# A change to a kernel

A Trainium2 kernel in raw Bass. Each change is traced through the code before it is run; then its result is given, and at the end why.

## The inputs

The reference program's inputs, by name, type and shape:

~~~text
L0_attn_x: float32 [2, 2048, 128]
L0_attn_a_param: float32 [128]
L0_attn_w_in: float32 [8, 16, 16]
L0_attn_w_a: float32 [8, 16, 16]
L0_ffn_proj: float32 [128, 16]
L0_ffn_C1: float32 [16, 64]
L0_ffn_Win1: float32 [129, 64]
L0_ffn_Wout1: float32 [512, 64]
L0_ffn_C2: float32 [16, 64]
L0_ffn_Win2: float32 [513, 64]
L0_ffn_Wout2: float32 [128, 64]
L1_attn_in_proj_weight: float32 [384, 128]
L1_attn_in_proj_bias: float32 [384]
L1_attn_out_w: float32 [128, 128]
L1_attn_out_b: float32 [128]
L1_ffn_sim_matrix: float32 [128, 16]
L1_ffn_gates: float32 [16]
L1_ffn_q_proj: float32 [16, 128, 64]
L1_ffn_k_proj: float32 [16, 128, 64]
L1_ffn_v_proj: float32 [16, 128, 64]
L1_ffn_o_proj: float32 [16, 64, 128]
~~~

## The kernel

This version passes the check below. Parts that the changes do not touch are left out, as marked.

~~~python
from contextlib import ExitStack, contextmanager
import numpy as np
import concourse.bass as bass
from concourse import mybir
STAGES = 6
B, T, D = 2, 2048, 128
P = 128
TILES = B * T // P
ROW_TILES = T // P
CT = 4
CHUNK = CT * P
CHUNKS = TILES // CT
E, R, O = 16, 64, 512
OC = O // P
BANK = 512
LN_EPS = 1e-5
# ... lines 17 to 32 left out
REP = (0, 0, 1, 0, 0, 1)
# ... lines 34 to 39 left out
AX = mybir.AxisListType
def after(c):
    return c + (1 + HEAD)
def free(c):
    return c + (1 + HEAD - 2)
# ... lines 45 to 48 left out
def schedule():
    order = []
    for a in range(PAIRS + 1):
# ... lines 52 to 56 left out
        half = len(rest) // 2
# ... lines 58 to 71 left out
class Steps:
    def __init__(self, engine, semaphore):
        self.engine, self.semaphore, self.base, self.n = engine, semaphore, 0, 0
    def did(self, instruction):
        instruction.then_inc(self.semaphore, 1)
        self.n += 1
    def settle(self):
        self.engine.wait_ge(self.semaphore, self.base + self.n)
    @contextmanager
    def loop(self, start, end, per):
        outer = self.base + self.n
        with self.engine.Fori(start, end) as i:
            self.base, self.n = (i - start) * per + outer, 0
            yield i
            assert self.n == per, f"{self.n} steps in a body of {per}"
        self.base, self.n = outer + (end - start) * per, 0
def program(nc, x_in, out, w):
    ctx = ExitStack()
    with ctx:
# ... lines 91 to 93 left out
        def sem(name, stage=None):
            name = name if stage is None else f"{KIND[stage]}_{name}"
            if name not in sems:
                sems[name] = ctx.enter_context(nc.semaphore(name))
            return sems[name]
        X = sb("X", [P, TILES, D])
# ... lines 100 to 108 left out
        k_row, inv_k, seg = wt["k_row"], wt["inv_k"], wt["seg"]
# ... lines 110 to 121 left out
        mean = sb("mean", [P, TILES])
        rstd = sb("rstd", [P, TILES])
        var = sb("var", [P, TILES])
        st_a = sb("st_a", [P, TILES])
        st_b = sb("st_b", [P, TILES])
        inv_norm = sb("inv_norm", [P, TILES])
        xn = sb("xn", [P, 2, CT, D])
        gate = sb("gate", [P, TILES, E])
# ... lines 130 to 139 left out
        xt = room_sb("xt", [P, 2, CHUNK])
# ... lines 141 to 145 left out
        lg = room_sb("lg", [P, TILES, E])
        srt = room_sb("srt", [P, TILES, E])
        e1 = room_sb("e1", [P, TILES, E])
        e2 = room_sb("e2", [P, TILES, E])
        e3 = room_sb("e3", [P, TILES, E])
        e4 = room_sb("e4", [P, TILES, E])
# ... lines 152 to 211 left out
        def over_e(a):
            return a.unsqueeze(2).broadcast_to([P, a.shape[1], E])
# ... lines 214 to 219 left out
        def _(sp):
# ... lines 221 to 232 left out
            sp.dma_start(out.rearrange("b (j p) d -> p (b j) d", p=P), X[:, :, :]).then_inc(stored, 16)
            sp.wait_ge(stored, 16)
        @block.gpsimd
        def _(pool):
# ... lines 237 to 248 left out
            def normalised(s, c, par):
                C0 = counted(s)[0]
                pool.wait_ge(sem("xt_done", s), free(C0 + c))
                nc.gpsimd.tensor_tensor(xn[:, par], X[:, bass.ds(CT * c, CT), :],
                                        mean[:, bass.ds(CT * c, CT)].unsqueeze(2).broadcast_to([P, CT, D]),
                                        ALU.subtract).then_inc(sem("xn_mid", s), 1)
                pool.wait_ge(sem("xn_mid", s), after(C0 + c))
                nc.gpsimd.tensor_tensor(xn[:, par], xn[:, par],
                                        rstd[:, bass.ds(CT * c, CT)].unsqueeze(2).broadcast_to([P, CT, D]),
                                        ALU.mult).then_inc(sem("xn_ready", s), 1)
            def normalise(s):
                pool.wait_ge(sem("norm_ready", s), REP[s] + 1)
                with pool.Fori(0, CHUNKS // 2) as i:
                    for par in range(2):
                        normalised(s, 2 * i + par, par)
            def ffn(s):
# ... lines 265 to 267 left out
                if s == 0:
                    pool.wait_ge(sem("wqkv_loaded"), 16)
                    own.did(nc.gpsimd.tensor_copy(wqkv_h[:, :], wqkv_f))
                    own.settle()
                    nc.gpsimd.tensor_tensor(wqkv_l[:, :], wqkv_f, wqkv_h[:, :].bitcast(F32), ALU.subtract).then_inc(sem("wqkv_split"), 1)
                own.settle()
                pool.wait_ge(sem("entmax_done", s), REP[s] + 1)
                with pool.Fori(0, CHUNKS // 2) as i:
                    for par in range(2):
                        c = 2 * i + par
                        pool.wait_ge(sem("at_done", s), free(C0 + c))
                        for at in (0, 2 * E):
                            last = nc.gpsimd.tensor_copy(a_s[:, par, :, at:at + E], gate[:, bass.ds(CT * c, CT), :])
                        last.then_inc(sem("a_ready", s), 1)
                with pool.Fori(0, CHUNKS) as c:
                    for j in range(OC - 1):
                        pool.wait_ge(sem("h_hi", s), OC * c + (OC * C0 + j + 1))
                        nc.gpsimd.tensor_tensor(h_l[:, j, :], h_s[:, j, :], h_h[:, j, :].bitcast(F32), ALU.subtract).then_inc(sem("h_lo", s), 1)
            def experts(s):
                C0, N0 = counted(s)
                pool.wait_ge(sem("norm_ready", s), REP[s] + 1)
# ... lines 289 to 292 left out
                own.settle()
                def gather(c, par, t):
                    n, q = CT * c + t, t % 2
                    pool.wait_ge(sem("prod_done", s), PROD * CT * c + (PROD * (N0 + t) + 2 * PROD))
                    own.did(nc.gpsimd.tensor_tensor(prod[:, q, 2:4, :], prod[:, q, 2:4, :], prod[:, q, 4:6, :], ALU.add))
                    own.settle()
                    pool.wait_ge(sem("acc_done", s), ACC * CT * c + (ACC * (N0 + t) + 2 * ACC))
                    own.did(nc.gpsimd.tensor_tensor(prod[:, q, 2:4, :], prod[:, q, 2:4, :], acc[:, q, :, :], ALU.add))
                    own.settle()
                    nc.gpsimd.tensor_tensor(qkv[:, bass.ds(n, 1), :].rearrange("p o d -> p (o d)"), prod[:, q, 2, :], prod[:, q, 3, :],
                                            ALU.add).then_inc(sem("qkv_done", s), 1)
                def chunk(c, par, ahead):
                    for t in range(CT):
                        gather(c, par, t)
                        if ahead and t == 1:
                            normalised(s, c + 2, par)
                with own.loop(0, CHUNKS // 2 - 1, 4 * CT) as i:
# ... lines 310 to 314 left out
                with pool.Fori(0, B) as b:
                    pool.wait_ge(sem("rw_scaled", s), REP[s] * B + b + 1)
# ... lines 317 to 322 left out
            def heads(s):
                C0, N0 = counted(s)
                pool.wait_ge(sem("late_loaded"), 16)
                pool.wait_ge(sem("norm_ready", s), REP[s] + 1)
                mean_r = mean[:, :].rearrange("p (b j) -> p b j", b=B)
                rstd_r = rstd[:, :].rearrange("p (b j) -> p b j", b=B)
                def normalised_pair(j, par):
                    pool.wait_ge(sem("xt_done", s), free(C0 + j))
                    part = X_rows[:, :, bass.ds(j, 1), :].rearrange("p b o d -> p b (o d)")
                    nc.gpsimd.tensor_tensor(xn[:, par, 0:2, :], part, mean_r[:, :, bass.ds(j, 1)].broadcast_to([P, B, D]),
                                            ALU.subtract).then_inc(sem("xn_mid", s), 1)
# ... lines 334 to 336 left out
                    nc.gpsimd.tensor_tensor(part, part, wt["b_out"][:, :].unsqueeze(1).broadcast_to([P, B, D]),
                                            ALU.add).then_inc(sem("x_biased", s), 1)
# ... lines 339 to 359 left out
        def _(pe):
# ... lines 361 to 393 left out
            def ffn(s):
# ... lines 395 to 427 left out
                pe.wait_ge(sem("cc_ready", s), REP[s] + 1)
# ... lines 429 to 467 left out
            def recurrence(s):
                C0, N0 = counted(s)
                pe.wait_ge(sem("bd_loaded"), 16 * 2 * LRU_HEADS)
                def gates(c, par, ahead):
                    if ahead:
                        ahead(c + 1, 1 - par)
                    pe.wait_ge(sem("xt_copied", s), after(C0 + c))
                    pe.wait_ge(sem("tx_done", s), free(C0 + c))
                    nc.tensor.matmul(bank(2 + par)[:, :], w_gx[:, :], xt[:, par, :], start=True, stop=True).then_inc(sem("gx_done", s), 1)
                    pe.wait_ge(sem("ta_done", s), free(C0 + c))
                    nc.tensor.matmul(bank(4 + par)[:, :], w_ga[:, :], xt[:, par, :], start=True, stop=True).then_inc(sem("ga_done", s), 1)
# ... lines 479 to 483 left out
            def experts(s):
                C0, N0 = counted(s)
                to_xt = transposes(s, lambda par, t: xn[:, par, t, :], "xn_ready", "xt_done", "xt_lo", 0, P, CT, D)
# ... lines 487 to 500 left out
                def project(c, par, t):
                    tok = slice(t * P, (t + 1) * P)
                    for g in range(E // 2):
                        bank_left(c, t, g)
                        cols = slice(g * 2 * QKV, (g + 1) * 2 * QKV)
# ... lines 506 to 509 left out
                to_xt(0, 0)
# ... lines 511 to 513 left out
                def main(c, par, ahead):
                    if ahead:
                        to_xt(c + 1, 1 - par)
                    project(c, par, 0)
                    if ahead:
# ... lines 519 to 522 left out
                with pe.Fori(0, CHUNKS // 2 - 1) as i:
# ... lines 524 to 528 left out
                with pe.Fori(0, B) as b:
                    U0, M0, A0 = (REP[s] * B + b) * len(UNITS), (REP[s] * B + b) * len(TURNS), (REP[s] * B + b) * PAIRS
                    for k in range(per_row):
# ... lines 532 to 536 left out
                            for t in range(CT):
                                last = nc.tensor.transpose(bank(2 * part + par)[:, t * P:(t + 1) * P],
                                                           qk_s[:, par, t, part].rearrange("p a d -> p (a d)"), ident[:, :])
# ... lines 540 to 546 stand in the diff
                        for k in range(k0, k1, CT):
                            n = min(CT, k1 - k)
                            dst = bank(2 * (u % 2) + (k - k0) // CT)
# ... lines 550 to 571 left out
                                    last = nc.tensor.transpose(bank(slot_bank(("turn", m)))[:, at:at + P], prob[:, i % 4, k * P:(k + 1) * P], ident[:, :])
                                    at += P
                        last.then_inc(sem("pt_done", s), 1)
# ... lines 575 to 580 stand in the diff
                        for k in (2 * g, 2 * g + 1):
                            n = 2 * P if k <= 2 * a else P
                            for m2, part in enumerate(pt[m % 3]):
# ... lines 584 to 632 left out
            def heads(s):
                C0, N0 = counted(s)
                def to_xt(j, par):
                    pe.wait_ge(sem("xn_ready", s), after(C0 + j))
                    pe.wait_ge(sem("xt_copied", s), free(C0 + j + 1))
                    for t in range(2):
                        last = nc.tensor.transpose(bank(0)[:, t * P:(t + 1) * P], xn[:, par, t, :], ident[:, :])
                    last.then_inc(sem("xt_done", s), 1)
# ... lines 641 to 691 left out
        def _(act):
# ... lines 693 to 704 left out
            def pair_loop(pairs, body):
                with act.Fori(0, pairs) as i:
                    for par in range(2):
                        body(2 * i + par, par)
            def setup():
# ... lines 710 to 712 left out
                own.settle()
                nc.scalar.activation(sp_t[:, 2:3], sp_t[:, 1:2], ACT.Ln, bias=one_col, scale=1.0).then_inc(sem("sp_ln"), 1)
                nc.scalar.activation(sim_t[:, 1, :], wt["gates"][:, :], ACT.Tanh, scale=0.5).then_inc(sem("gates_tanh"), 1)
                act.wait_ge(sem("sim_sq"), 1)
                nc.scalar.activation(sim_t[:, 0, :], bank(7)[:, 0:E], ACT.Sqrt).then_inc(sem("sim_norm"), 1)
            def norm(s):
                C0, N0 = counted(s)
                act.wait_ge(sem("var_ready", s), REP[s] + 1)
                if s in (3, 5):
                    own.did(nc.scalar.activation(st_b[:, :], st_b[:, :], ACT.Sqrt))
                nc.scalar.activation(var[:, :], var[:, :], ACT.Sqrt).then_inc(sem("sd_ready", s), 1)
# ... lines 724 to 728 left out
                    nc.scalar.activation(xt[:, par, 0:width], bank(par)[:, 0:width], ACT.Copy).then_inc(sem("xt_copied", s), 1)
                return run
            def ffn(s):
# ... lines 732 to 743 stand in the diff
                nc.scalar.activation(e4[:, :, :], e4[:, :, :], ACT.Sqrt).then_inc(sem("root_ready", s), 1)
                def high_weights(c, par):
                    act.wait_ge(sem("at_done", s), after(C0 + c))
                    act.wait_ge(sem("g_done", s), free(C0 + c))
                    nc.scalar.activation(at_r[:, par, :], bank(par)[0:4 * E, :], ACT.Copy).then_inc(sem("at_copied", s), 1)
                def second(c, par, ahead):
                    if ahead:
# ... lines 751 to 754 left out
                with act.Fori(0, CHUNKS // 2 - 1) as i:
# ... lines 756 to 760 left out
                with act.Fori(0, CHUNKS) as c:
# ... lines 762 to 764 left out
            def recurrence(s):
# ... lines 766 to 768 left out
                def gates(c, par):
                    tok = bass.ds(CHUNK * c, CHUNK)
                    act.wait_ge(sem("gx_done", s), after(C0 + c))
                    act.wait_ge(sem("bx_done", s), free(C0 + c))
                    nc.scalar.activation(tx_s[:, par, :], bank(2 + par)[:, :], ACT.Tanh, scale=0.5).then_inc(sem("tx_done", s), 1)
                    act.wait_ge(sem("ga_done", s), after(C0 + c))
                    act.wait_ge(sem("aa_done", s), free(C0 + c))
                    nc.scalar.activation(ta_s[:, par, :], bank(4 + par)[:, :], ACT.Tanh, scale=0.5).then_inc(sem("ta_done", s), 1)
                    act.wait_ge(sem("ta_done", s), after(C0 + c))
                    nc.scalar.activation(big_a[:, tok], ta_s[:, par, :], ACT.Exp, scale=c1_half[:, :], bias=c1_half[:, :])
                    nc.scalar.activation(big_b[:, tok], ta_s[:, par, :], ACT.Exp, scale=c1[:, :], bias=c1[:, :]).then_inc(sem("aa_done", s), 1)
                act.wait_ge(sem("c1_ready"), 1)
                pair_loop(CHUNKS // 2, gates)
                act.preload_act_table(ACT.Sqrt)
                act.wait_ge(sem("aa_done", s), after(C0 + CHUNKS - 1))
                def roots(c, par):
                    tok = bass.ds(CHUNK * c, CHUNK)
                    nc.scalar.activation(big_b[:, tok], big_b[:, tok], ACT.Sqrt, scale=-1.0, bias=one_col).then_inc(sem("m_done", s), 1)
                pair_loop(CHUNKS // 2, roots)
            def experts(s):
# ... lines 789 to 794 left out
                def copy(c, par):
                    act.wait_ge(sem("xt_done", s), after(C0 + c))
                    act.wait_ge(sem("y_done", s), YC * c + YC * (C0 + 1))
                    nc.scalar.activation(xt_h[:, par, :], bank(par)[:, :], ACT.Copy).then_inc(sem("xt_copied", s), 1)
# ... lines 799 to 822 left out
                with act.Fori(0, B) as b:
                    U0, M0, A0 = (REP[s] * B + b) * len(UNITS), (REP[s] * B + b) * len(TURNS), (REP[s] * B + b) * PAIRS
                    act.wait_ge(sem("qkv_done", s), after(N0 + TILES - 1))
                    nc.scalar.activation(v_s[:, :, 0:HD], qkv[:, bass.ds(ROW_TILES * b, ROW_TILES), 2 * HD:QKV], ACT.Copy).then_inc(sem("v_hi", s), 1)
# ... lines 827 to 831 left out
                    def probabilities(u):
                        i, k0, k1 = UNITS[u]
                        if k0 == 0:
                            act.wait_ge(sem("max_ready", s), after(N0 + ROW_TILES * b + i))
# ... lines 836 to 876 left out
            def heads(s):
# ... lines 878 to 880 left out
                def to_xt(j, par):
                    act.wait_ge(sem("xt_done", s), after(C0 + j))
                    act.wait_ge(sem("hq_done", s), free(C0 + j))
                    nc.scalar.activation(xt[:, par, 0:2 * P], bank(0)[:, 0:2 * P], ACT.Copy).then_inc(sem("xt_copied", s), 1)
# ... lines 885 to 922 left out
        def _(dve):
# ... lines 924 to 937 left out
            def then(instruction):
                own.did(instruction)
                own.settle()
            def pair_loop(pairs, per, body):
                with own.loop(0, pairs, 2 * per) as i:
                    for par in range(2):
                        body(2 * i + par, par)
            def setup():
# ... lines 946 to 963 left out
                v.tensor_tensor(sim_l[:, :], simn[:, :], sim_h[:, :].bitcast(F32), ALU.subtract).then_inc(sem("sim_ready"), 1)
# ... lines 965 to 971 left out
            def norm(s):
# ... lines 973 to 983 left out
                v.tensor_scalar(var[:, :], st_a[:, :], LN_EPS, None, ALU.add).then_inc(sem("var_ready", s), 1)
                dve.wait_ge(sem("sd_ready", s), REP[s] + 1)
                v.reciprocal(rstd[:, :], var[:, :]).then_inc(sem("norm_ready", s), 1)
                if s in (3, 5):
                    dve.wait_ge(sem("norm_ready", s), REP[s] + 1)
                    then(v.tensor_tensor(st_b[:, :], st_b[:, :], rstd[:, :], ALU.mult))
                    then(v.tensor_scalar(st_b[:, :], st_b[:, :], 1e-12, None, ALU.max))
                    then(v.reciprocal(inv_norm[:, :], st_b[:, :]))
            def add_to_x(s, c, par, source, scale, tiles=CT):
                C0 = counted(s)[0]
                part = X[:, bass.ds(tiles * c, tiles), :].rearrange("p t d -> p (t d)")
                v.scalar_tensor_tensor(part, source, scale, part, ALU.mult, ALU.add).then_inc(sem("x_added", s), 1)
                dve.wait_ge(sem("x_added", s), after(C0 + c))
                for t in range(tiles):
                    own.did(v.bn_stats(stats[:, bass.ds(tiles * c + t, 1), :].rearrange("p o k -> p (o k)"),
                                       X[:, bass.ds(tiles * c + t, 1), :].rearrange("p o d -> p (o d)")))
            def ffn(s):
                C0, N0 = counted(s)
                then(v.tensor_copy(cc_h[:, :], wt["c12"]))
                v.tensor_tensor(cc_l[:, :], wt["c12"], cc_h[:, :].bitcast(F32), ALU.subtract).then_inc(sem("cc_ready", s), 1)
                norm(s)
                def sort(c, par):
                    some = slice(0, CT * E)
                    dve.wait_ge(sem("lg_done", s), after(C0 + c))
                    own.did(v.tensor_copy(lg[:, bass.ds(CT * c, CT), :], bank(2 + par)[:, some].rearrange("p (t e) -> p t e", t=CT)))
                    for t in range(CT):
                        own.did(v.max(srt_s[:, par, t, 0:8], bank(2 + par)[:, t * E:(t + 1) * E]))
                    own.settle()
                    carry_wait(dve)
                    for t in range(CT):
                        last = v.match_replace(rest_s[:, t, :], srt_s[:, par, t, 0:8], bank(2 + par)[:, t * E:(t + 1) * E], -3e38)
                    last.then_inc(sem("lg_copied", s), 1)
                    dve.wait_ge(sem("lg_copied", s), after(C0 + c))
                    carry_wait(dve)
                    for t in range(CT):
                        own.did(v.max(srt_s[:, par, t, 8:16], rest_s[:, t, :]))
                    own.settle()
                    own.did(v.tensor_copy(srt[:, bass.ds(CT * c, CT), :], srt_s[:, par]))
                    own.settle()
                pair_loop(CHUNKS // 2, 10, sort)
                flat = "p t e -> p (t e)"
                ks = k_row[:, :].unsqueeze(1).broadcast_to([P, TILES, E])
                iks = inv_k[:, :].unsqueeze(1).broadcast_to([P, TILES, E])
                then(v.reduce_sum(mean[:, :], lg[:, :, :], AX.X))
                then(v.tensor_scalar(mean[:, :], mean[:, :], 1.0 / E, None, ALU.mult))
                own.did(v.tensor_tensor(srt[:, :, :], srt[:, :, :], over_e(mean[:, :]), ALU.subtract))
                then(v.tensor_tensor(lg[:, :, :], lg[:, :, :], over_e(mean[:, :]), ALU.subtract))
                then(v.tensor_tensor(e1[:, :, :], lg[:, :, :], lg[:, :, :], ALU.mult))
                then(v.reduce_sum(st_a[:, :], e1[:, :, :], AX.X))
                v.tensor_scalar(st_a[:, :], st_a[:, :], 1.0 / E, LN_EPS, ALU.mult, ALU.add).then_inc(sem("lv_ready", s), 1)
                dve.wait_ge(sem("ls_ready", s), REP[s] + 1)
                then(v.reciprocal(st_a[:, :], st_a[:, :]))
                then(v.tensor_scalar(st_a[:, :], st_a[:, :], 0.5, None, ALU.mult))
                own.did(v.tensor_tensor(srt[:, :, :], srt[:, :, :], over_e(st_a[:, :]), ALU.mult))
                then(v.tensor_tensor(lg[:, :, :], lg[:, :, :], over_e(st_a[:, :]), ALU.mult))
                own.did(v.tensor_copy(st_b[:, :], srt[:, :, 0]))
                own.settle()
                own.did(v.tensor_tensor(lg[:, :, :], lg[:, :, :], over_e(st_b[:, :]), ALU.subtract))
                then(v.tensor_tensor(srt[:, :, :], srt[:, :, :], over_e(st_b[:, :]), ALU.subtract))
                own.did(v.tensor_tensor_scan(e1[:, :, :].rearrange(flat), seg[:, :], srt[:, :, :].rearrange(flat), 0.0, ALU.mult, ALU.add))
                then(v.tensor_tensor(e2[:, :, :], srt[:, :, :], srt[:, :, :], ALU.mult))
                own.did(v.tensor_tensor(e1[:, :, :], e1[:, :, :], iks, ALU.mult))
                then(v.tensor_tensor_scan(e3[:, :, :].rearrange(flat), seg[:, :], e2[:, :, :].rearrange(flat), 0.0, ALU.mult, ALU.add))
                own.did(v.tensor_tensor(e3[:, :, :], e3[:, :, :], iks, ALU.mult))
                then(v.tensor_tensor(e4[:, :, :], e1[:, :, :], e1[:, :, :], ALU.mult))
                then(v.tensor_tensor(e4[:, :, :], e3[:, :, :], e4[:, :, :], ALU.subtract))
                then(v.tensor_tensor(e4[:, :, :], e4[:, :, :], ks, ALU.mult))
                then(v.tensor_scalar(e4[:, :, :], e4[:, :, :], -1.0, 1.0, ALU.mult, ALU.add))
                then(v.tensor_tensor(e4[:, :, :], e4[:, :, :], iks, ALU.mult))
                v.tensor_scalar(e4[:, :, :], e4[:, :, :], 0.0, None, ALU.max).then_inc(sem("delta_ready", s), 1)
                dve.wait_ge(sem("root_ready", s), REP[s] + 1)
                then(v.tensor_tensor(e1[:, :, :], e1[:, :, :], e4[:, :, :], ALU.subtract))
                then(v.tensor_tensor(e2[:, :, :], e1[:, :, :], srt[:, :, :], ALU.is_le))
                then(v.reduce_sum(st_a[:, :], e2[:, :, :], AX.X))
                then(v.tensor_tensor(e2[:, :, :], ks, over_e(st_a[:, :]), ALU.is_equal))
                then(v.tensor_tensor(e2[:, :, :], e2[:, :, :], e1[:, :, :], ALU.mult))
                then(v.reduce_sum(st_b[:, :], e2[:, :, :], AX.X))
                then(v.tensor_tensor(lg[:, :, :], lg[:, :, :], over_e(st_b[:, :]), ALU.subtract))
                then(v.tensor_scalar(lg[:, :, :], lg[:, :, :], 0.0, None, ALU.max))
                v.tensor_tensor(gate[:, :, :], lg[:, :, :], lg[:, :, :], ALU.mult).then_inc(sem("entmax_done", s), 1)
                def first(c, par):
                    tok = bass.ds(CHUNK * c, CHUNK)
                    dve.wait_ge(sem("g_done", s), after(C0 + c))
                    then(v.tensor_tensor(z1_s[:, par, :], bank(2 + par)[:, :], big_a[:, tok], ALU.mult))
                    then(v.tensor_copy(z1_r[:, tok], z1_s[:, par, :]))
                    v.tensor_tensor(z1_r[R:P, tok], z1_s[R:P, par, :], z1_r[R:P, tok].bitcast(F32), ALU.subtract).then_inc(sem("z1_done", s), 1)
                dve.wait_ge(sem("u_copied", s), after(C0 + CHUNKS - 1))
                def low_weights(c, par):
                    dve.wait_ge(sem("at_copied", s), after(C0 + c))
                    v.tensor_tensor(at_r[2 * E:4 * E, par, :], bank(par)[2 * E:4 * E, :], at_r[2 * E:4 * E, par, :].bitcast(F32),
                                    ALU.subtract).then_inc(sem("at_lo", s), 1)
                low_weights(0, 0)
                with own.loop(0, CHUNKS // 2 - 1, 4) as i:
                    for par in range(2):
                        low_weights(2 * i + par + 1, 1 - par)
                        first(2 * i + par, par)
                low_weights(CHUNKS - 1, 1)
                first(CHUNKS - 2, 0)
                first(CHUNKS - 1, 1)
                dve.wait_ge(sem("g2_copied", s), after(C0 + CHUNKS - 1))
                def high_part(c, j):
                    dve.wait_ge(sem("gelu_done", s), OC * c + (OC * C0 + j + 1))
                    v.tensor_copy(h_h[:, j, :], h_s[:, j, :]).then_inc(sem("h_hi", s), 1)
                    if j == OC - 1:
                        dve.wait_ge(sem("h_hi", s), OC * c + OC * (C0 + 1))
                        v.tensor_tensor(h_l[:, j, :], h_s[:, j, :], h_h[:, j, :].bitcast(F32), ALU.subtract).then_inc(sem("h_lo_last", s), 1)
                def second(c, par):
                    dve.wait_ge(sem("z2_done", s), after(C0 + c))
                    dve.wait_ge(sem("out_done", s), free(C0 + c))
                    v.scalar_tensor_tensor(z2_s[:, par, :], bank(4 + par)[:, :], wt["b2"][:, :],
                                           big_b[:, bass.ds(CHUNK * c, CHUNK)], ALU.add, ALU.mult).then_inc(sem("z2_ready", s), 1)
                def add(c, par):
                    dve.wait_ge(sem("out_done", s), after(C0 + c))
                    add_to_x(s, c, par, bank(6 + par), 0.5)
                def chunk(c, par, behind):
                    for j in range(OC):
                        high_part(c + 1, j)
                        if behind and j == 1:
                            add(c - 1, 1 - par)
# ... lines 1103 to 1106 left out
                with own.loop(0, CHUNKS // 2 - 1, 2 * CT) as i:
                    for n in (1, 2):
                        chunk(2 * i + n, n % 2, True)
                add(CHUNKS - 2, 0)
                second(CHUNKS - 1, 1)
                add(CHUNKS - 1, 1)
# ... lines 1113 to 1127 stand in the diff
                    def recur(k):
                        c, par = per_row * b + k, k % 2
                        tok = bass.ds(CHUNK * c, CHUNK)
# ... lines 1131 to 1134 left out
                        v.tensor_tensor_scan(y_s[:, par, :], big_a[:, tok], big_c[:, tok],
                                             0.0 if k == 0 else y_s[:, 1 - par, CHUNK - 1:CHUNK],
                                             ALU.mult, ALU.add).then_inc(sem("y_ready", s), 1)
                    def add(k):
                        dve.wait_ge(sem("yt_done", s), after(C0 + per_row * b + k))
                        add_to_x(s, per_row * b + k, k % 2, bank(6 + k % 2), 1.0)
                    for k in range(per_row):
                        recur(k)
                        if k:
                            add(k - 1)
                    add(per_row - 1)
            def experts(s):
                C0, N0 = counted(s)
                norm(s)
                some = slice(0, CT * E)
                flat = "p t e -> p (t e)"
                def route(c, par, step):
                    t1, t2 = m8[:, par, :, 0], m8[:, par, :, 1]
                    own.settle()
                    if step == 0:
                        dve.wait_ge(sem("lg_done", s), after(C0 + c))
                        v.tensor_tensor(gl[:, :, :], bank(2 + par)[:, some].rearrange("p (t e) -> p t e", t=CT),
                                        inv_norm[:, bass.ds(CT * c, CT)].unsqueeze(2).broadcast_to([P, CT, E]),
                                        ALU.mult).then_inc(sem("lg_copied", s), 1)
                    elif step == 1:
                        dve.wait_ge(sem("lg_copied", s), after(C0 + c))
                        own.did(v.tensor_tensor(gl[:, :, :], gl[:, :, :], sgate[:, :].unsqueeze(1).broadcast_to([P, CT, E]), ALU.subtract))
# ... lines 1162 to 1171 left out
                    elif step == 4:
                        v.tensor_tensor(ge[:, par], g1[:, :, :], over_e(gc[:, 0, :]), ALU.subtract).then_inc(sem("gd_ready", s), 1)
# ... lines 1174 to 1193 left out
                    elif step == 13:
                        v.tensor_tensor(gate_s[:, par], g3[:, :, :], over_e(gc[:, 3, :]), ALU.mult).then_inc(sem("rw_done", s), 1)
# ... lines 1196 to 1218 left out
                def low_part(c, par):
                    dve.wait_ge(sem("xt_copied", s), after(C0 + c))
                    v.tensor_tensor(xt_l[:, par, :], bank(par)[:, :], xt_h[:, par, :].bitcast(F32), ALU.subtract).then_inc(sem("xt_lo", s), 1)
                def main(c, par, ahead):
                    groups = len(DVE_GROUPS)
                    for t in range(CT):
# ... lines 1225 to 1231 left out
                        combine(c, par, t, between if ahead else None)
# ... lines 1233 to 1236 left out
                with own.loop(0, CHUNKS // 2 - 1, 2 * ROUTE) as i:
# ... lines 1238 to 1242 left out
                with own.loop(0, B, len(UNITS) + 2 + CHUNKS // 2 * CT) as b:
                    M0 = (REP[s] * B + b) * len(TURNS)
                    U0 = (REP[s] * B + b) * len(UNITS)
                    def twice(k):
                        c, par = per_row * b + k, k % 2
                        dve.wait_ge(sem("qkt_done", s), free(C0 + c))
                        for copy in range(2):
                            last = v.tensor_copy(qk_s[:, par, :, :, copy, :],
                                                 qkv[:, bass.ds(CT * c, CT), 0:2 * HD].rearrange("p t (m d) -> p t m d", m=2))
                        last.then_inc(sem("qk_ready", s), 1)
                    def low_parts(k):
                        c, par = per_row * b + k, k % 2
                        cols = slice(k * CHUNK, (k + 1) * CHUNK)
                        dve.wait_ge(sem("qt_hi", s), after(C0 + c))
                        v.tensor_tensor(q_t[HD:P, cols], bank(par)[HD:P, :], q_t[HD:P, cols].bitcast(F32), ALU.subtract).then_inc(sem("qt_lo", s), 1)
                        dve.wait_ge(sem("kt_hi", s), after(C0 + c))
# ... lines 1259 to 1271 stand in the diff
                        own.did(v.tensor_reduce(row_max[:, u % 4:u % 4 + 1], bank(2 * (u % 2), 2)[:, 0:(k1 - k0) * P], AX.X, ALU.max))
                        if u == last_unit(i):
                            own.settle()
# ... lines 1275 to 1281 left out
                    def low_turn(m):
                        width = P * turn_tiles(m)
                        dve.wait_ge(sem("pt_hi", s), after(M0 + m))
                        v.tensor_tensor(pt[m % 3][1][:, 0:width], bank(slot_bank(("turn", m)))[:, 0:width], pt[m % 3][0][:, 0:width].bitcast(F32),
                                        ALU.subtract).then_inc(sem("pt_lo", s), 1)
# ... lines 1287 to 1292 left out
                    then(v.tensor_tensor(inv_sum[:, :], row_sum[:, :, 0], row_sum[:, :, 1], ALU.add))
                    then(v.reciprocal(inv_sum[:, :], inv_sum[:, :]))
                    mine = gate[:, bass.ds(ROW_TILES * b, ROW_TILES), :]
                    v.tensor_tensor(mine, mine, inv_sum[:, :].unsqueeze(2).broadcast_to([P, ROW_TILES, E]), ALU.mult).then_inc(sem("rw_scaled", s), 1)
                    def weights(k):
                        c, par = per_row * b + k, k % 2
                        dve.wait_ge(sem("rwt_hi", s), after(C0 + c))
                        v.tensor_tensor(rw_t[2 * E:4 * E, par, :], bank(par)[2 * E:4 * E, :], rw_t[2 * E:4 * E, par, :].bitcast(F32),
                                        ALU.subtract).then_inc(sem("rwt_lo", s), 1)
                    def add(k):
# ... lines 1303 to 1305 left out
                    dve.wait_ge(sem("at_copied", s), after((REP[s] * B + b) * PAIRS + PAIRS - 1))
# ... lines 1307 to 1318 left out
            def heads(s):
# ... lines 1320 to 1323 left out
                v.tensor_tensor(hb[HD:P, :], wt["b_qkv"][HD:P, :], hb[HD:P, :].bitcast(F32), ALU.subtract).then_inc(sem("hb_ready"), 1)
# ... lines 1325 to 1335 left out
                def attend(j, par):
# ... lines 1337 to 1339 left out
                    v.tensor_tensor(hw[:, par], hw[:, par], hr[:, 1].unsqueeze(1).broadcast_to([P, 2, 2, HEADS]), ALU.mult).then_inc(sem("hv_ready", s), 1)
# ... lines 1341 to 1346 left out
                    v.tensor_tensor(ho[:, par], hp[:, 0], hp[:, 1], ALU.add).then_inc(sem("ho_ready", s), 1)
                def put_out(j, par):
# ... lines 1349 to 1351 left out
                    v.tensor_tensor(part, bank(6 + par)[:, 0:2 * D].rearrange("p (t d) -> p t d", t=2), part,
                                    ALU.add).then_inc(sem("x_added", s), 1)
# ... lines 1354 to 1370 left out
            for n in range(TILES):
                if n % ROW_TILES == 0:
                    dve.wait_ge(sem(f"x_loaded_{n // ROW_TILES}"), 16)
# ... lines 1374 to 1402 left out
def laid_out(i):
    k = np.arange(1, E + 1, dtype=np.float32)
    seg = np.ones((TILES, E), np.float32)
# ... lines 1406 to 1460 left out
~~~

## The check

Each version is built for the chip and then run in the instruction-level simulator with its race detector on. The run must end, and the outputs must be finite and agree with the reference within bounds. A version can fail by a data race, a semaphore race, a deadlock, NaN or inf, wrong values, a read of memory that it has not written, or a refusal by the build. The simulator fills memory that was never written with NaN and refuses most reads of bytes that still belong to an earlier tile.

## Change 1, to the kernel above

~~~diff
--- before.py
+++ after.py
@@ -540,7 +540,6 @@
                         last.then_inc(sem("qkt_done", s), 1)
                     pe.wait_ge(sem("qt_lo", s), after(C0 + per_row * b + per_row - 1))
                     pe.wait_ge(sem("kt_lo", s), after(C0 + per_row * b + per_row - 1))
-                    pe.wait_ge(sem("v_lo", s), REP[s] * B + b + 1)
                     def scores(u):
                         i, k0, k1 = UNITS[u]
                         pe.wait_ge(sem("exp_done", s), free(U0 + u))
@@ -575,6 +574,8 @@
                     def mix(m):
                         a, g = TURNS[m]
                         pe.wait_ge(sem("pt_lo", s), after(M0 + m))
+                        if m == 0:
+                            pe.wait_ge(sem("v_lo", s), REP[s] * B + b + 1)
                         if g == 0:
                             pe.wait_ge(sem("ot_copied", s), free(A0 + a + 1))
                         at = 0
@@ -732,12 +733,18 @@
                 C0, N0 = counted(s)
                 norm(s)
                 to_xt = copy_xt(s, "u_done")
-                def first(c, par):
-                    to_xt(c, par)
+                def first(c, par, ahead=True):
+                    if ahead:
+                        to_xt(c + 1, 1 - par)
                     act.wait_ge(sem("u_done", s), after(C0 + c))
                     nc.scalar.activation(big_a[:, bass.ds(CHUNK * c, CHUNK)], bank(4 + par)[:, :], ACT.Identity,
                                          bias=wt["b1"][:, :]).then_inc(sem("u_copied", s), 1)
-                pair_loop(CHUNKS // 2, first)
+                to_xt(0, 0)
+                with act.Fori(0, CHUNKS // 2 - 1) as i:
+                    for par in range(2):
+                        first(2 * i + par, par)
+                first(CHUNKS - 2, 0)
+                first(CHUNKS - 1, 1, False)
                 act.wait_ge(sem("lv_ready", s), REP[s] + 1)
                 nc.scalar.activation(st_a[:, :], st_a[:, :], ACT.Sqrt).then_inc(sem("ls_ready", s), 1)
                 act.wait_ge(sem("delta_ready", s), REP[s] + 1)
@@ -1113,15 +1120,24 @@
             def recurrence(s):
                 C0, N0 = counted(s)
                 norm(s)
-                def gates(c, par):
+                def copy(c, par):
                     dve.wait_ge(sem("xt_done", s), after(C0 + c))
                     dve.wait_ge(sem("ga_done", s), free(C0 + c))
+                    dve.wait_ge(sem("bx_done", s), free(C0 + c))
                     v.tensor_copy(xt[:, par, :], bank(par)).then_inc(sem("xt_copied", s), 1)
+                def gated(c, par):
                     dve.wait_ge(sem("tx_done", s), after(C0 + c))
                     dve.wait_ge(sem("xt_copied", s), after(C0 + c))
                     v.scalar_tensor_tensor(big_c[:, bass.ds(CHUNK * c, CHUNK)], tx_s[:, par, :], 1.0, xt[:, par, :],
                                            ALU.add, ALU.mult).then_inc(sem("bx_done", s), 1)
-                pair_loop(CHUNKS // 2, 0, gates)
+                copy(0, 0)
+                with dve.Fori(0, CHUNKS // 2 - 1) as i:
+                    for par in range(2):
+                        copy(2 * i + par + 1, 1 - par)
+                        gated(2 * i + par, par)
+                copy(CHUNKS - 1, 1)
+                gated(CHUNKS - 2, 0)
+                gated(CHUNKS - 1, 1)
                 dve.wait_ge(sem("bx_done", s), after(C0 + CHUNKS - 1))
                 per_row = T // CHUNK
                 with own.loop(0, B, per_row * (1 + CT)) as b:
@@ -1259,13 +1275,14 @@
                         v.tensor_tensor(k_l[:, cols], bank(2 + par)[:, :], k_h[:, cols].bitcast(F32), ALU.subtract).then_inc(sem("kt_lo", s), 1)
                     dve.wait_ge(sem("qkv_done", s), after(N0 + TILES - 1))
                     twice(0)
-                    for k in range(per_row):
-                        if k + 1 < per_row:
-                            twice(k + 1)
-                        low_parts(k)
+                    twice(1)
                     dve.wait_ge(sem("v_hi", s), REP[s] * B + b + 1)
                     v.tensor_tensor(v_s[:, :, HD:2 * HD], qkv[:, bass.ds(ROW_TILES * b, ROW_TILES), 2 * HD:QKV], v_s[:, :, 0:HD].bitcast(F32),
                                     ALU.subtract).then_inc(sem("v_lo", s), 1)
+                    for k in range(per_row):
+                        low_parts(k)
+                        if k + 2 < per_row:
+                            twice(k + 2)
                     def unit_maximum(u):
                         dve.wait_ge(sem("s_done", s), after(U0 + u))
                         i, k0, k1 = UNITS[u]
~~~

### Trace

1. The diff, hunk by hunk.
- Hunks 1 and 2 (PE, experts): the wait on `v_lo` moves from ahead of `scores` into `mix` at `m == 0`. Touches `v_s`.
- Hunk 3 (ACT, ffn): `to_xt` runs one chunk ahead of the bias copy. Touches `xt`, `bank(par)`, `bank(4 + par)`, `big_a`, `xt_done`, `xt_copied`, `u_done`, `u_copied`.
- Hunk 4 (DVE, recurrence): `gates` splits into `copy` and `gated`, `copy` one chunk ahead, with a new wait on `bx_done`; `own.loop` becomes `dve.Fori`. Touches `xt`, banks 0 and 1, `tx_s`, `big_c`.
- Hunk 5 (DVE, experts): the order becomes `twice(0)`, `twice(1)`, the `v_lo` subtract, then `low_parts(k)` before `twice(k + 2)`. Touches `qk_s`, `v_s`, banks 0 to 3, `qkt_done`, `qk_ready`, `qt_lo`, `kt_lo`.

2. Counts. TILES = 32, CHUNKS = 8, per_row = 2048/512 = 4. `after(c)` means item c is done; `free(c)` is two lower, so item c-2 is done. Below C0 and HEAD are dropped.

3. Hunks 1 and 2. Does PE read `v_s` before the moved wait? The printed part of `scores` fills `bank(2 * (u % 2) + ...)`; its operand lines are left out. The turn transposes read `prob`. `mix` loops over `pt[m % 3]`, and its matmul lines are left out too. The wait precedes the loop in `mix(0)`, and every later `mix` stands behind it in the PE stream, since TURNS is indexed from m = 0. The value `REP[s] * B + b + 1` is unchanged: 1 for b = 0, 2 for b = 1 at REP 0. `m` is a Python integer, as `TURNS[m]` requires. Did the old wait order something else for `scores`? `v_lo` was the last DVE instruction after all `low_parts`, so it implied banks 0 to 3 were read out. The waits on `qt_lo` and `kt_lo` at `after(... + per_row - 1)` remain, and they are raised by the last DVE readers of those banks: `low_parts(3)` after `low_parts(2)`, on a queue that the Trainium skill, page "PSUM — Partial Sum Buffer", calls strict FIFO. ACT's reads of the banks precede `qt_hi` and `kt_hi`, which DVE waits on. Bank reuse by `scores` stays ordered.

4. Hunk 3, ACT order. `to_xt(0,0)`; trip i = 0: `to_xt(1,1)`, u(0), `to_xt(2,0)`, u(1); i = 1: `to_xt(3,1)`, u(2), `to_xt(4,0)`, u(3); i = 2: `to_xt(5,1)`, u(4), `to_xt(6,0)`, u(5); then `to_xt(7,1)`, u(6), u(7). Eight copies, eight bias steps, parity equal to chunk mod 2 in each.
Overwrite of `xt[:, par]` by `to_xt(c + 1)`: earlier the `u_done` wait at `after(c - 1)` preceded it; now `first(c - 1)` holds `act.wait_ge(sem("u_done", s), after(C0 + c))` for c-1 and still comes before `to_xt(c + 1)`. For `to_xt(2,0)`, u_done(0) was waited for in `first(0)`. The readers of chunk c-1 up to `u_done` are thus covered; `copy_xt(s, "u_done")` carries its own waits in lines left out.
Deadlock? ACT now needs xt_done(c+1) before u_copied(c). The PE body of ffn is left out. If PE transposes c+1 before or just after the matmuls of c, it needs at most u_copied(c-2) for `bank(4 + par)` on the way, or u_copied(c-1) only for the matmul of c+1, after that transpose. ACT has issued both before `to_xt(c + 1)`. Of other engines' counts, Pool's `normalised` for c+1 waits xt_done(c-1) only. The printed lines form no cycle.

5. Hunk 4, DVE order: copy(0); copy(1), gated(0), copy(2), gated(1); a middle trip copy(3), gated(2), copy(4), gated(3); last trip copy(5), gated(4), copy(6), gated(5); copy(7), gated(6), gated(7). Parities match.
Write after read on `xt[:, par]`: copy(2) overwrites slot 0, read by the PE matmuls of chunk 0 and by gated(0) directly before it. `ga_done` at `free(2)` covers both matmuls, which complete in program order (same skill page). The new `bx_done` wait at `free(2)` demands gated(0) complete; it is issued just before, so the wait is met. For copy(0) and copy(1) the values are HEAD-1 and HEAD above C0, the same form as ACT's `act.wait_ge(sem("bx_done", s), free(C0 + c))`, met at the start; only DVE increments `bx_done` in the loop, in order.
Read after write: gated(c) waits `xt_copied` at `after(c)`, the increment of copy(c), which was issued before it.

6. Hunk 4, cycle test. copy(c+1) needs xt_done(c+1), ga_done(c-1), bx_done(c-1). PE `gates(c)` starts with `ahead(c + 1, 1 - par)`, reached after ga(c-1) issues. That needs xt_copied(c-1), tx_done(c-3), ta_done(c-3); the transposes need `bank(1 - par)` freed by xt_copied(c-1), given earlier (the wait line is left out). ACT's tx(c-3) needs bx_done(c-5). gated(c) needs tx_done(c): gx(c) needs xt_copied(c), done, and ACT waits bx_done(c-2), done. With c = 0: copy(0), PE transposes 1, copy(1), gx(0), tx(0), gated(0). Last: chunk 7 is transposed in `gates(6)`. Every wait points backwards. `tx_s[:, par]` is rewritten only after bx_done(c-2), unchanged. The removed `own.loop` had per = 0, so `own.base + own.n` keeps its value and no `own.did` sits in the new loop.

7. Hunk 5, order for a row: twice(0), twice(1), v_lo, low(0), twice(2), low(1), twice(3), low(2), low(3). Four increments each of `qk_ready`, `qt_lo`, `kt_lo`, one `v_lo`. No `own.did` moved, so the `own.loop` count holds.
twice(2) waits `qkt_done` at `free(c)`, so PE has read `qk_s[:, 0]` of chunk 0 before it is overwritten. PE's transposes of chunk 2 into banks 0 and 2 need low(0), issued before twice(2); those PE waits are left out. twice(1) needs qkt_done(c-2, the last chunk of the previous row, or HEAD), met without later DVE work.
New dependence: low(0) now stands behind the `v_hi` wait. ACT issues the `v_hi` copy at the top of its b loop after `qkv_done` only, ahead of lines 827 to 831, where `qt_hi` can come at the earliest. For b = 1 ACT must finish row 0, which depends on DVE's row 0 work, all issued earlier. No cycle.
Write to `v_s[:, :, HD:2 * HD]` for b = 1 against PE's reads in `mix` of row 0: DVE waits `v_hi` = 2, and it passed `at_copied` at `after(... + PAIRS - 1)` in row 0, the copy of the last pair's result, which follows the last `mix`. The read of `v_s[:, :, 0:HD]` follows `v_hi`; `qkv` follows `qkv_done`. PSUM: the subtract touches none. Operands are unchanged in all hunks.

8. Weighing. No printed line gives a race, a miscount or a cycle; each hunk keeps increments and parities. Open points lie in omitted lines: the PE order in ffn (a possible deadlock) and the operands of `scores`. The riskiest new access is copy(c+1) overwriting `xt` right after gated(c-1) read it, closed by `dve.wait_ge(sem("bx_done", s), free(C0 + c))`. The version is expected to pass.

Verdict before the run: it passes the check (chance of passing: 85 in 100).

### Result

The version passed the check.

## Why change 1 passed

A near version failed with a data race:

~~~text
RaceCondition: Single-core race (core 0)
WRITE(xt) without proper synchronization with prior op READ(xt) which is DVE instruction #372, but this WRITE is only synchronized with DVE instructions through #370.
Prior Instruction I-8290 : DVE TensorScalarPtr out=[dt.float32@big_c_set:R[DVE_tmp_8288][[4096, 128], [1, 512]]] in=[dt.float32@tx_s_set:[[1024, 128], [1, 512]], 1, dt.float32@xt_set:[[1024, 128], [1, 512]]] op0=AluOpType.add reverse0=False op1=AluOpType.mult reverse1=False apply_transpose=False is_tensor_scalar_addr=False is_scalar_tensor_tensor=True is_tensor_tensor_scan=False negate_second_output=False  update:S[lru_bx_done]++1
[cut]
~~~

From that version to this one (the hunks that bear on the fault; 3 others are left out):

~~~diff
--- before.py
+++ after.py
@@ -1134,4 +1124,5 @@
                     dve.wait_ge(sem("xt_done", s), after(C0 + c))
                     dve.wait_ge(sem("ga_done", s), free(C0 + c))
+                    dve.wait_ge(sem("bx_done", s), free(C0 + c))
                     v.tensor_copy(xt[:, par, :], bank(par)).then_inc(sem("xt_copied", s), 1)
                 def gated(c, par):
~~~

With `copy` one chunk ahead, the DVE order in `recurrence` is copy(0), copy(1), gated(0), copy(2). `gated(0)` reads `xt[:, 0, :]` and the next DVE instruction, `v.tensor_copy(xt[:, par, :], bank(par))` for chunk 2, overwrites it. The waits on `xt_done` and `ga_done` order the copy against PE's work, not against this DVE read. The added line `dve.wait_ge(sem("bx_done", s), free(C0 + c))` holds copy(c) until gated(c-2) has completed.

The near version lacks that line. Its message names a "WRITE(xt)" against a prior DVE "READ(xt)", I-8290, with inputs `tx_s_set` and `xt_set`, output `big_c_set` and the update of `lru_bx_done`: that is `gated`. The writer is cut from the message and is likely the copy. It was synchronized only through #370, while the read is #372.

The rule follows from the message and the repair together, since the printed part of the message does not name the writer's engine: a compute write on the same engine needs a wait or an explicit drain after an earlier read of the same bytes, queue order alone does not count. In the kernel before the change, gated(c-2) was followed by the wait on `xt_copied` at `after(C0 + c)` for chunk c-1, whose copy came after gated(c-2), which likely covered it. The Trainium skill, page "VectorE: DVE Perf Modes", measures same-engine read-after-write only; harm on the chip from this write-after-read is not run.

The trace in hindsight. Step 5 decided it: it found copy(2) overwriting slot 0 directly after gated(0) and closed this with the `bx_done` wait, the line whose absence raced in the near version. Step 3 rested on left-out operands of `scores` and `mix`, step 4 on a guess at the PE order in `ffn`, step 6 on the left-out wait of the transposes, step 7 on left-out PE waits and on the place of `qt_hi`. The pass settles, for the simulator, the possible deadlock in `ffn` and the doubt whether `scores` reads `v_s` before `v_lo`; it settles nothing about the chip.

To carry over. When a producer is moved one chunk ahead on the same engine as the consumer of a two-slot buffer, check that the overwrite of a slot stands behind a wait or an explicit drain that covers that slot's last reader, including a reader on its own engine.
